# A change to a kernel

A Trainium2 kernel in raw Bass. Each change is traced through the code before it is run; then its result is given, and at the end why.

## The inputs

From the reference program:

~~~python
kernel_name = 'mk_recurrent_d2_jaxref_r8_09d4a2'
~~~

The reference program's inputs, by name, type and shape:

~~~text
L0_attn_x: float32 [1, 1024, 256]
L0_attn_wq: float32 [256, 16, 128]
L0_attn_wk: float32 [256, 16, 128]
L0_attn_wv: float32 [256, 16, 128]
L0_attn_wo: float32 [16, 128, 256]
L0_attn_q_scale: float32 [128]
L0_attn_k_scale: float32 [128]
L0_ffn_router_w: float32 [32, 256]
L0_ffn_e_bias: float32 [32]
L0_ffn_W_gate: float32 [32, 256, 128]
L0_ffn_W_up: float32 [32, 256, 128]
L0_ffn_W_down: float32 [32, 128, 256]
L0_ffn_shared_gate: float32 [256, 256]
L0_ffn_shared_up: float32 [256, 256]
L0_ffn_shared_down: float32 [256, 256]
L1_attn_Wq: float32 [256, 128]
L1_attn_Wk: float32 [256, 128]
L1_attn_Wkg1: float32 [256, 16]
L1_attn_Wkg2: float32 [16, 128]
L1_attn_bkg2: float32 [128]
L1_attn_Wv: float32 [256, 256]
L1_attn_Wg: float32 [256, 256]
L1_attn_bg: float32 [256]
L1_attn_Wo: float32 [256, 256]
L1_attn_ln1_w: float32 [256]
L1_attn_ln2_w: float32 [256]
L1_attn_W1: float32 [256, 704]
L1_attn_W3: float32 [256, 704]
L1_attn_W2: float32 [704, 256]
L1_ffn_router_w: float32 [256, 64]
L1_ffn_router_bias: float32 [64]
L1_ffn_wg: float32 [64, 256, 64]
L1_ffn_wu: float32 [64, 256, 64]
L1_ffn_wd: float32 [64, 64, 256]
L1_ffn_swg: float32 [2, 256, 256]
L1_ffn_swu: float32 [2, 256, 256]
L1_ffn_swd: float32 [2, 256, 256]
~~~

## The kernel

This version passes the check below. Parts that the changes do not touch are left out, as marked.

~~~python
import concourse.bass as bass
import numpy as np
from concourse import mybir
from contextlib import ExitStack
F32 = mybir.dt.float32
F16 = mybir.dt.float16
I32 = mybir.dt.int32
U32 = mybir.dt.uint32
ALU = mybir.AluOpType
ACT = mybir.ActivationFunctionType
AX = mybir.AxisListType
P = 128
T = 1024
NT = T // P
D = 256
DC = D // P
HALF = 512
# ... lines 18 to 23 left out
CAP = int(np.ceil(1.25 * T / E0))
SLOTS = E0 * CAP
ST = SLOTS // P
ROUTE_SCALE = 2.5
IS = 256
# ... lines 29 to 31 left out
HID = 704
# ... lines 33 to 41 left out
        self.engine, self.done, self.count = engine, done, 0
# ... lines 43 to 53 left out
    env.update(ident=ident, ident16=ident16)
    done = env["sem"]("ident_done")
    with nc.Block() as block:
        @block.gpsimd
        def _(pool):
            chain = Chain(pool, done)
            for m in (ident, ident16):
                chain(pool.memset(m[:, :], 0.0))
                chain(pool.affine_select(out=m[:, :], in_=m[:, :], compare_op=ALU.not_equal, fill=1.0,
                                         base=0, pattern=[[-1, P]], channel_multiplier=1))
# ... lines 64 to 69 left out
def mixture_masks(nc, env, sb):
# ... lines 71 to 74 left out
    env.update(ones16=ones16, upper16=upper16, steps=steps, slot_expert=slot_expert)
    done = env["sem"]("masks_done")
    def fill(pool):
# ... lines 78 to 83 left out
        band(pool, chain, slot_expert[:, :, :], 0, [[P, ST], [-CAP, E0]], 1, CAP)
# ... lines 85 to 88 left out
    env.update(spread=spread, gather_h=gather_h)
    done = env["sem"]("head_masks_done")
# ... lines 91 to 95 left out
def layer_norm(nc, env, tag, x, xn, xnT, interleaved=False, loads=None, side=None, stats=None,
               squares=None):
    sem, ident, psum = env["sem"], env["ident"], env["psum"]
    with ExitStack() as local:
        if stats is None:
            raw = local.enter_context(nc.sbuf_tensor(tag + "_stats", [P, NT, 6], F32))
            mv = local.enter_context(nc.sbuf_tensor(tag + "_mv", [P, NT, 2], F32))
# ... lines 103 to 109 left out
        with nc.Block() as block:
# ... lines 111 to 115 left out
            def _(dve):
                if stats is None:
                    for n in range(NT):
                        if n % X_TILES == 0:
                            dve.wait_ge(env["x_loaded"][n // X_TILES], 16)
                        dve.bn_stats(raw[:, n, :], x[:, n, :]).then_inc(stats_done, 1)
                    for n in range(NT):
                        dve.wait_ge(stats_done, n + 1)
                        dve.bn_aggr(mv[:, n, :], raw[:, n, :]).then_inc(mv_done, 1)
                    dve.wait_ge(mv_done, NT)
                dve.tensor_scalar(var[:, :], mv[:, :, 1], LN_EPS, None, ALU.add).then_inc(var_ready, 1)
                dve.wait_ge(std_ready, 1)
                dve.reciprocal(inv[:, :], std[:, :]).then_inc(inv_done, 1)
                dve.wait_ge(inv_done, 1)
                for n in range(NT):
                    dve.tensor_scalar(xn[:, n, :], x[:, n, :], mv[:, n, 0:1], inv[:, n:n + 1],
                                      ALU.subtract, ALU.mult).then_inc(xn_ready, 1)
            @block.scalar
            def _(act):
                act.wait_ge(var_ready, 1)
                act.activation(std[:, :], var[:, :], ACT.Sqrt).then_inc(std_ready, 1)
                for n in range(NT):
                    act.wait_ge(xT_ready, n + 1)
                    act.activation(xnT[:, :, n * P:(n + 1) * P],
                                   psum[:, n % 2, 0:D].rearrange("p (c t) -> p c t", c=DC),
                                   ACT.Copy).then_inc(evac_done, 1)
                    if squares:
                        act.wait_ge(xn_ready, n + 1)
                        squares(act, n)
            @block.tensor
            def _(pe):
                for n in range(NT):
                    pe.wait_ge(xn_ready, n + 1)
                    if n >= 2:
                        pe.wait_ge(evac_done, n - 1)
                    for c in range(DC):
                        channels = xn[:, n, c::DC] if interleaved else xn[:, n, c * P:(c + 1) * P]
                        last = pe.transpose(psum[:, n % 2, c * P:(c + 1) * P], channels, ident[:, :])
                    last.then_inc(xT_ready, 1)
# ... lines 155 to 163 left out
def route0(nc, env, router_w, e_bias):
    sem, psum, ident = env["sem"], env["psum"], env["ident"]
    xnT, ones16, upper16, steps = env["xnT"], env["ones16"], env["upper16"], env["steps"]
    member, wk_h, wk_l, xn_h, xn_l = (env[k] for k in ("member", "wk_h", "wk_l", "xn_h", "xn_l"))
    xg_h, xg_l, w_slot, slot_expert = env["xg_h"], env["xg_l"], env["w_slot"], env["slot_expert"]
    with ExitStack() as local:
# ... lines 170 to 180 left out
        wmask = tmp("wmask", [P, ST, E0])
        IC = IS // P
        w3T = env["shared_wT"]
        w3 = [tmp(f"w{i}", [P, 2, D]) for i in range(3)]
        sg, up = env["shared_silu"], env["shared_up"]
# ... lines 186 to 199 left out
        turned = psum[:, 7, 0:DC * E0].rearrange("p (c e) -> p c e", c=DC)
        ws = psum[:, 6, 0:ST * E0].rearrange("p (s e) -> p s e", s=ST)
# ... lines 202 to 207 left out
        with nc.Block() as block:
            @block.sync
            def _(sp):
                for e in range(EB):
                    load_expert(sp, env, e, e)
                for b in range(2):
                    sp.wait_ge(w_ready, b + 1)
                    load_expert(sp, env, EB + b, b)
                sp.wait_ge(xn_split, 1)
                for n in range(NT):
                    sp.wait_ge(member_ready, n + 1)
                    sp.dma_start_transpose(env["turned"][n], member[:, n, :, :].rearrange("p e c -> p (e c)"))\
                      .then_inc(env["members_turned"], 16)
                for b in range(2, EB):
                    sp.wait_ge(w_ready, b + 1)
                    load_expert(sp, env, EB + b, b)
            @block.tensor
            def _(pe):
                pe.wait_ge(loaded[0], 16)
                for c in range(DC):
                    last = pe.transpose(turned[:, c, :], rw[:, c * P:(c + 1) * P], ident[0:E0, 0:E0])
# ... lines 229 to 243 left out
                def shared_gate_up(step):
                    t, ic = step // IC, step % IC
                    if step >= 2:
                        pe.wait_ge(up_done, step - 1)
                    for j in range(2):
                        for c in range(DC):
                            last = pe.matmul(psum[:, 2 * (step % 2) + j, :], w3T[j][:, c, ic * P:(ic + 1) * P],
                                             xnT[:, c, t * HALF:(t + 1) * HALF], start=(c == 0), stop=(c == DC - 1))
                    last.then_inc(gu_ready, 1)
                for step in range(2 * IC - 1):
                    shared_gate_up(step)
# ... lines 255 to 260 left out
                shared_gate_up(2 * IC - 1)
                pe.wait_ge(up_done, 2 * IC - 1)
                pe.wait_ge(xn_split, 1)
                for n in range(NT):
                    pe.wait_ge(member_ready, n + 1)
                    for c, k, bank in pieces:
                        if n == 0 and bank == 2:
                            pe.wait_ge(up_done, 2 * IC)
# ... lines 269 to 276 left out
                for s in range(ST):
# ... lines 278 to 283 left out
            def _(act):
                act.wait_ge(rwT_ready, 1)
                act.activation(rwT[:, :, :], turned, ACT.Copy).then_inc(rwT_done, 1)
                act.wait_ge(logits_ready, 1)
                act.activation(prob[:, :, :], logits, ACT.Sigmoid).then_inc(prob_ready, 1)
                for i in range(3):
                    act.wait_ge(wT_ready, i + 1)
                    act.activation(w3T[i][:, :, :], psum[:, i, :].rearrange("p (c x) -> p c x", c=2),
                                   ACT.Copy).then_inc(wT_done, 1)
                def weights_high(e):
                    act.wait_ge(env["expert_loaded"][e], 48)
                    act.activation(w_h[e][:, :, :], wf[e][:, :, :], ACT.Copy, scale=WSCALE).then_inc(w_high, 1)
                    act.wait_ge(w_high, 2 * e + 1)
                    act.activation(wf[e][:, :, :], wf[e][:, :, :], ACT.Copy, scale=WSCALE).then_inc(w_high, 1)
                for step in range(2 * IC):
                    act.wait_ge(gu_ready, step + 1)
                    bank = 2 * (step % 2)
                    act.activation(sg[step], psum[:, bank, :], ACT.Silu)
                    act.activation(up[step], psum[:, bank + 1, :], ACT.Copy).then_inc(up_done, 1)
                    weights_high(step)
                for e in range(2 * IC, EB):
                    weights_high(e)
                for i, (c, k, bank) in enumerate(pieces):
                    at, size = cuts[k]
                    act.wait_ge(gathered, i + 1)
                    act.activation(xg_h[:, c, at:at + size], psum[:, bank, 0:size], ACT.Copy).then_inc(xg_done, 1)
            @block.gpsimd
            def _(pool):
                def weights_low(e):
                    pool.wait_ge(w_high, 2 * e + 2)
                    pool.tensor_tensor(w_l[e][:, :, :], wf[e][:, :, :], w_h[e][:, :, :], ALU.subtract).then_inc(w_ready, 1)
                xn = env["xn"]
                pool.tensor_copy(xn_h[:, :, :], xn[:, :, :]).then_inc(high_done, 1)
                pool.wait_ge(high_done, 1)
                pool.tensor_tensor(xn_l[:, :, :], xn[:, :, :], xn_h[:, :, :], ALU.subtract).then_inc(xn_split, 1)
                pool.wait_ge(dve_done, MAXIMA)
                weights_low(0)
                pool.wait_ge(dve_done, REPLACED)
                weights_low(1)
                pool.wait_ge(member_ready, NT)
                for e in range(2, EB):
                    weights_low(e)
            @block.vector
            def _(dve):
# ... lines 328 to 330 left out
                chain(dve.tensor_tensor(sc[:, :, :], prob[:, :, :], bcast(bias[:, :], 1, NT), ALU.add))
# ... lines 332 to 334 left out
                chain(dve.tensor_tensor(sums[:, :, :], hi2[:, :, :], lo2[:, :, :], ALU.add))
                chain(dve.tensor_tensor(lo2[:, :, 0], hi2[:, :, 0], hi2[:, :, 1], ALU.add))
# ... lines 337 to 344 left out
                chain(dve.tensor_scalar(es[:, :, 0:E0], es[:, :, 0:E0], 0.0, None, ALU.add))
# ... lines 346 to 349 left out
                chain(dve.tensor_scalar(wsum[:, :], wsum[:, :], 1e-20, None, ALU.add))
# ... lines 351 to 354 left out
                chain(dve.scalar_tensor_tensor(keep[:, :, :], pos, float(CAP), sel[:, :, :], ALU.is_lt, ALU.mult))
                chain(dve.scalar_tensor_tensor(place[:, :, :], pos, 1.0, keep[:, :, :], ALU.add, ALU.mult))
# ... lines 357 to 359 left out
                for n in range(NT):
                    dve.tensor_tensor(member[:, n, :, :], bcast(place[:, n, :], 2, CAP),
# ... lines 362 to 366 left out
                dve.wait_ge(ws_ready, 1)
                dve.tensor_tensor(wmask[:, :, :], ws, slot_expert[:, :, :], ALU.mult).then_inc(wm_done, 1)
                dve.wait_ge(wm_done, 1)
                dve.reduce_sum(w_slot[:, :], wmask[:, :, :], AX.X).then_inc(wm_done, 1)
EB = 8
def load_expert(sp, env, e, b):
    w_gate, w_up, w_down = env["expert_weights"]
    wf, loaded = env["wf"][b], env["expert_loaded"][b]
    for j, src in enumerate((w_gate, w_up)):
        sp.dma_start(wf[:, DC * j:DC * (j + 1), :].rearrange("p c i -> p (c i)"),
                     src[bass.ds(e, 1), :, :].rearrange("o (p c) i -> p (o c i)", p=P)).then_inc(loaded, 16)
    sp.dma_start(wf[:, 2 * DC:, :].rearrange("p c d -> p (c d)"),
                 w_down[bass.ds(e, 1), :, :].rearrange("o i d -> (o i) d")).then_inc(loaded, 16)
def experts0(nc, env):
    sem, psum, xg_h, xg_l, yT, wf, loaded = (env[k] for k in ("sem", "psum", "xg_h", "xg_l", "yT", "wf", "expert_loaded"))
    w_h, w_l, w_ready = (env[k] for k in ("w_h", "w_l", "w_ready"))
    with ExitStack() as local:
        def tmp(name, shape, dt=F32):
            return local.enter_context(nc.sbuf_tensor("e0_" + name, shape, dt))
        BANKS = 4
        sg, hf = ([tmp(f"{n}{b}", [P, CAP]) for b in range(BANKS)] for n in ("sg", "hf"))
# ... lines 388 to 393 stand in the diff
                    e = at - late
                    if 0 <= e < (E0 - EB if prepares else E0):
                        do(e // EB, e % EB)
        with nc.Block() as block:
            @block.sync
            def _(sp):
                for e in range(2 * EB, E0):
                    sp.wait_ge(w_ready, e - EB + 1)
                    load_expert(sp, env, e, e % EB)
            @block.tensor
            def _(pe):
                def gate_up(i, b):
                    pe.wait_ge(w_ready, EB * i + b + 1)
                    slots = bass.ds((EB * i + b) * CAP, CAP)
                    for j in range(2):
                        out = psum[:, b % BANKS, j * CAP:(j + 1) * CAP]
                        for c in range(DC):
                            wh, wl = w_h[b][:, DC * j + c, :], w_l[b][:, DC * j + c, :]
                            pe.matmul(out, wh, xg_h[:, c, slots], start=(c == 0), stop=False)
                            pe.matmul(out, wh, xg_l[:, c, slots], start=False, stop=False)
                            last = pe.matmul(out, wl, xg_h[:, c, slots], start=False, stop=(c == DC - 1))
                    last.then_inc(gu_ready, 1)
                def down(i, b):
# ... lines 417 to 429 stand in the diff
                    act.wait_ge(gu_ready, EB * i + b + 1)
                    act.activation(sg[b % BANKS][:, :], psum[:, b % BANKS, 0:CAP], ACT.Silu,
                                   scale=1.0 / WSCALE).then_inc(silu_done, 1)
                def hidden_high(i, b):
                    act.wait_ge(h_ready, EB * i + b + 1)
                    act.activation(h_h[b % BANKS][:, :], hf[b % BANKS][:, :], ACT.Copy).then_inc(hh_ready, 1)
                def next_high(i, b):
# ... lines 437 to 443 stand in the diff
                    dve.wait_ge(silu_done, EB * i + b + 1)
                    dve.scalar_tensor_tensor(hf[b % BANKS][:, :], psum[:, b % BANKS, CAP:2 * CAP], 1.0 / WSCALE,
                                             sg[b % BANKS][:, :], ALU.mult, ALU.mult).then_inc(h_ready, 1)
                def hidden_low(i, b):
                    dve.wait_ge(hh_ready, EB * i + b + 1)
                    dve.tensor_tensor(h_l[b % BANKS][:, :], hf[b % BANKS][:, :], h_h[b % BANKS][:, :],
                                      ALU.subtract).then_inc(hl_ready, 1)
# ... lines 451 to 457 stand in the diff
                    dve.scalar_tensor_tensor(w_l[b][:, :, :], wf[b][:, :, :], WSCALE, w_h[b][:, :, :],
                                             ALU.mult, ALU.subtract).then_inc(w_ready, 1)
# ... lines 460 to 483 stand in the diff
                env["head_weights"].split_first(pool)
            @block.tensor
            def _(pe):
                def turn_rows(s):
                    if s >= 2:
                        pe.wait_ge(yl_done, s - 1)
                    for c in range(DC):
                        last = pe.transpose(psum[:, s % 2, c * P:(c + 1) * P], yT[:, c, s * P:(s + 1) * P], ident[:, :])
                    last.then_inc(y_ready, 1)
# ... lines 493 to 504 stand in the diff
                for s in range(ST):
                    if s + 2 < ST:
                        turn_rows(s + 2)
# ... lines 508 to 521 stand in the diff
                    act.wait_ge(o_done, n + 1)
                    act.activation(gate0[:, n, :], gate0[:, n, :], ACT.Silu)
            @block.vector
            def _(dve):
                for s in range(ST):
                    dve.wait_ge(y_ready, s + 1)
                    dve.tensor_scalar(yw_h[:, s, :], psum[:, s % 2, 0:D], w_slot[:, s:s + 1], None,
                                      ALU.mult).then_inc(yh_done, 1)
                    dve.wait_ge(yh_done, s + 1)
                    dve.scalar_tensor_tensor(yw_l[:, s, :], psum[:, s % 2, 0:D], w_slot[:, s:s + 1], yw_h[:, s, :],
# ... lines 532 to 538 stand in the diff
        def tmp(name, shape, dt=F32):
            return local.enter_context(nc.sbuf_tensor(name, shape, dt))
        env["fill_masks"] = mixture_masks(nc, env, tmp)
        env["member"] = tmp("member", [P, NT, E0, CAP], F16)
        env["wk_h"], env["wk_l"] = tmp("wk_h", [P, NT, E0], F16), tmp("wk_l", [P, NT, E0], F16)
        env["yT"] = tmp("yT", [P, DC, SLOTS])
        env["w_slot"] = tmp("w_slot", [P, ST])
        env["shared_weights"] = [w["L0_ffn_shared_" + k] for k in ("gate", "up", "down")]
        env["shared_wT"] = [tmp(f"shared_wT{i}", [P, 2, D]) for i in range(3)]
        env["shared_hT"] = tmp("shared_hT", [P, IS // P, T])
        xn_h, xn_l = tmp("xn_h", [P, NT, D], F16), tmp("xn_l", [P, NT, D], F16)
        env["xn_h"], env["xn_l"] = xn_h, xn_l
        with ExitStack() as experts:
            def part(name, shape, dt=F32):
                return experts.enter_context(nc.sbuf_tensor(name, shape, dt))
            env["xg_h"], env["xg_l"] = part("xg_h", [P, DC, SLOTS], F16), part("xg_l", [P, DC, SLOTS], F16)
            env["wf"] = [part(f"wf{b}", [P, 3 * DC, P]) for b in range(EB)]
            env["w_h"], env["w_l"] = ([part(f"w{x}{b}", [P, 3 * DC, P], F16) for b in range(EB)] for x in "hl")
            env["members_turned"] = env["sem"]("members_turned")
            env["w_high"], env["w_ready"] = env["sem"]("e0_wh"), env["sem"]("e0_w")
            env["expert_loaded"] = [env["sem"](f"expert_loaded{b}") for b in range(EB)]
            env["expert_weights"] = [w["L0_ffn_" + k] for k in ("W_gate", "W_up", "W_down")]
            silu = nc.alloc_sbuf_tensor_at("r0_sg", [P, 2 * IS // P, HALF], F32, offset=203 * 1024)
            env["shared_silu"] = [silu[:, step, :] for step in range(2 * IS // P)]
            env["shared_up"] = [half[:, c, :].bitcast(F32) for half in (env["xT_h"], env["xT_l"]) for c in range(DC)]
            late = nc.alloc_sbuf_tensor_at("c0_turned", [P, NT - IN_XN, ST, P], F16, offset=211 * 1024)
            rows = env["xn"][:, :, :].rearrange("p n d -> p (n d)").bitcast(F16)
            env["turned"] = [rows[:, n * SLOTS:(n + 1) * SLOTS].rearrange("p (s t) -> p s t", t=P) for n in range(IN_XN)] \
# ... lines 567 to 572 left out
        sem = env["sem"]
# ... lines 574 to 609 left out
        sem = env["sem"]
# ... lines 611 to 670 left out
def attention0(nc, env, w):
    sem, psum, ident = env["sem"], env["psum"], env["ident"]
# ... lines 673 to 680 left out
    VB, PB = 3, 3
# ... lines 682 to 721 left out
    with ExitStack() as local:
# ... lines 723 to 738 left out
        pT = [tmp(f"pT{g}", [P, KT, 2, HALF], F16) for g in range(2)]
# ... lines 740 to 742 left out
        turned = [sem(f"a0_tu{b}") for b in range(PB)]
        (scale_ready, made, high_done, low_done, ss_ready, var_ready, pow_ready, r_ready, qkn_ready, s_ready, max_ready,
         exp_ready, part_ready, share_ready, p_high, p_low, pv_ready, o_high, o_low) = (
            sem("a0_" + s) for s in (
                "sc", "mu", "hi", "lo", "ss", "vr", "pw", "rr", "qn", "s", "mx", "ex", "pa", "sh", "ph", "pl", "pv", "oh", "ol"))
# ... lines 748 to 758 left out
        def tile_high(act, t, m):
            i = QT * t + m
            act.wait_ge(share_ready, i + 1)
            if i >= PB:
                act.wait_ge(turned[i % PB], 16 * (i // PB))
            act.activation(halves[i % PB][:, :, 0, :], ex[m % 2][:, :].rearrange("p (k q) -> p k q", q=P), ACT.Copy,
# ... lines 765 to 770 left out
        def turn_tile(sp, t, m):
# ... lines 772 to 775 left out
            sp.dma_start_transpose(pT[g][:, :, :, cols].rearrange("p k a q -> p (k a) q"),
                                   halves[i % PB][:, :, :, :].rearrange("p k a q -> p (k a q)")).then_inc(turned[i % PB], 16)
        def wait_turned(engine, t, g):
            for i in range(QT * t + 4 * g, QT * t + 4 * g + 4):
                engine.wait_ge(turned[i % PB], 16 * (i // PB + 1))
        def high_outputs(act, t, g):
            act.wait_ge(pv_ready, 2 * t + g + 1)
            act.activation(oT_h[:, t, g * HALF:(g + 1) * HALF], psum[:, O_BANKS[g], :], ACT.Copy, scale=1.0 / PROB).then_inc(o_high, 1)
        def low_outputs(dve, t, g):
            dve.wait_ge(o_high, 2 * t + g + 1)
            low, high = (x[:, t, g * HALF:(g + 1) * HALF] for x in (oT_l, oT_h))
# ... lines 787 to 794 left out
        with nc.Block() as block:
            @block.sync
            def _(sp):
                def load(h):
                    sp.wait_ge(w_ready, h - 1)
                    weights.load(sp, h, h % 2)
                for i, name in enumerate(("L0_attn_q_scale", "L0_attn_k_scale")):
                    sp.dma_start(scales[:, i:i + 1], w[name].rearrange("(p a) -> p a", a=1)).then_inc(scale_loaded[i], 16)
                load(2)
                for k in range(2):
                    later.load(sp, k)
                for t in range(H):
                    turn_tile(sp, t, 0)
                    if t + 3 < H:
                        load(t + 3)
                    turn_tile(sp, t, 1)
                    if t > 0:
                        later.store(sp, t - 1)
                    if 0 < t < later.CHUNKS - 1:
                        later.load(sp, t + 1)
                    turn_tile(sp, t, 2)
                    if t == H - 1:
                        sp.wait_ge(ss_ready, 2 * H)
                        sp.wait_ge(made, unit_count(H - 2, ("side", 1, NS - 1)))
                        later.wait_stored(sp, later.WO_CHUNKS)
                        for part, dst in enumerate(env["wo_halves"]):
                            sp.dma_start(dst.rearrange("p h e -> p (h e)"), env["split_rest"][:, part, 0:H * D])\
                              .then_inc(wo_loaded, 16)
                    for m in range(3, QT):
                        turn_tile(sp, t, m)
                sp.wait_ge(wo_loaded, 32)
# ... lines 826 to 856 left out
            def _(pe):
# ... lines 858 to 872 left out
                def side(t, unit, r):
# ... lines 874 to 885 left out
                    else:
# ... lines 887 to 891 left out
                        for k in range(tiles):
                            n = g * tiles + k
                            dst = out[:, k * cols:(k + 1) * cols]
                            for c in range(DC):
                                xh, xl = (x[:, c, n * P:(n + 1) * P] for x in (xT_h, xT_l))
# ... lines 897 to 901 left out
                def scores(t, m, b, turned):
                    if m == 0:
                        pe.wait_ge(low_done, turned)
# ... lines 905 to 950 left out
            def _(act):
                def side(t, unit, r):
# ... lines 953 to 958 left out
                    if kind == "qk":
# ... lines 960 to 963 left out
                        act.activation(qk[:, two, :, :].rearrange("p n j d -> p (n j d)"), bank, ACT.Copy).then_inc(high_done, 1)
                    elif kind == "turn":
# ... lines 966 to 969 left out
                        act.activation(qkT_h[b][:, j, cols], bank, ACT.Copy, scale=qk_scale[:, j:j + 1]).then_inc(high_done, 1)
# ... lines 971 to 1002 left out
            def _(dve):
                def squares(u, half, copied):
# ... lines 1005 to 1011 left out
                    dve.tensor_scalar(ss[:, cols], ss[:, cols], 1.0 / HD, RMS_EPS0 * WSCALE * WSCALE, ALU.mult,
                                      ALU.add).then_inc(var_ready, 1)
# ... lines 1014 to 1034 left out
                def shares(t, m):
                    dve.wait_ge(exp_ready, QT * t + m + 1)
                    dve.tensor_scalar(part[:, m:m + 1], total[:, m:m + 1], 1.0 / PROB, 0.0, ALU.mult, ALU.add).then_inc(part_ready, 1)
# ... lines 1038 to 1070 left out
class Router1:
    def __init__(self, nc, env, w, keep):
        sem, self.psum = env["sem"], env["psum"]
# ... lines 1074 to 1124 left out
        for out, pattern, base, step in ((self.main_place, [[P, E1]], OVER * P + 1, 0), (self.experts, [[1, E1]], 0, 0), (self.rank, [[0, 1]], 0, 1),
                                         (self.reach, [[0, 1]], P - 1 - SLOTS1, P)):
# ... lines 1127 to 1160 left out
    def find_slots(self, dve):
# ... lines 1162 to 1170 left out
        dve.tensor_scalar(self.slot[:, :, :], self.best_key[:, :, 0:K1], -1.0, None, ALU.add).then_inc(self.slot_ready, 1)
    def find_windows(self, dve):
        chain, some = self.chain, slice(0, OVER)
        start1 = self.start1[some, :]
        extra, extra_upto, before, mine, part = (
            x[:, :] for x in (self.extra, self.extra_upto, self.extra_before, self.mine, self.part))
# ... lines 1177 to 1183 left out
        extra_upto, before = self.extra_upto[some, :], self.extra_before[some, :]
# ... lines 1185 to 1189 left out
        dve.tensor_scalar(self.extra_offset[:, :], self.found[:, 0:1], float(SLOTS1), None, ALU.add).then_inc(self.table_ready, 1)
# ... lines 1191 to 1193 left out
        dve.tensor_scalar(self.main_offset[:, :], self.start1[0:1, :], -1.0, None, ALU.add).then_inc(self.table_ready, 1)
# ... lines 1195 to 1228 left out
class Shared1:
    QUARTERS = SH1 // P
    def __init__(self, nc, env, w, keep):
        sem = env["sem"]
        self.psum, self.xT_h, self.xT_l = env["psum"], env["xT_h"], env["xT_l"]
# ... lines 1234 to 1236 left out
        (self.gu_ready, self.silu_done, self.up_done, self.h_ready, self.hh_ready, self.hl_ready, self.y_ready, self.y_done) = (
            sem("s1_" + s) for s in ("gu", "si", "up", "h", "hh", "hl", "y", "yd"))
# ... lines 1239 to 1243 left out
    def gate_up(self, pe, k):
# ... lines 1245 to 1258 left out
    def silu(self, act, k):
# ... lines 1260 to 1264 left out
        act.activation(self.up[half][:, :], self.psum[:, 5, :], ACT.Copy, scale=1.0 / WSCALE).then_inc(self.up_done, 1)
    def hidden(self, pool, k):
        pool.wait_ge(self.silu_done, k + 1)
        pool.wait_ge(self.up_done, k + 1)
        pool.tensor_tensor(self.up[k % 2][:, :], self.sg[k % 2][:, :], self.up[k % 2][:, :], ALU.mult).then_inc(self.h_ready, 1)
    def high(self, act, k):
        act.wait_ge(self.h_ready, k + 1)
        act.activation(self.h_h[k][:, :], self.up[k % 2][:, :], ACT.Copy).then_inc(self.hh_ready, 1)
# ... lines 1273 to 1277 left out
    def down(self, pe, n):
        pe.wait_ge(self.hl_ready, 2 * self.QUARTERS)
        if n >= 4:
            pe.wait_ge(self.y_done, n - 3)
# ... lines 1282 to 1289 left out
        last.then_inc(self.y_ready, 1)
    def down_done(self, act, n, out):
        act.wait_ge(self.y_ready, n + 1)
        act.activation(out[:, n, :], self.down_slot(n), ACT.Copy, scale=1.0 / WSCALE).then_inc(self.y_done, 1)
class Blocks1:
# ... lines 1295 to 1298 left out
        self.psum, self.table, self.xTs = env["psum"], router.table, xTs
        self.gu_src, self.dn_src = [w["L1_ffn_" + k] for k in ("wg", "wu")], w["L1_ffn_wd"]
        self.y_dram = nc.dram_tensor("block_outputs", [WINDOWS * P, D], F32, kind="Internal").ap()
        sem = env["sem"]
# ... lines 1303 to 1308 left out
        self.laid, self.gu_ready, self.silu_ready, self.h_ready, self.y_ready, self.y_done = (
            sem("e1_" + s) for s in ("la", "gu", "si", "h", "y", "yd"))
# ... lines 1311 to 1327 left out
    def load(self, sp, q):
# ... lines 1329 to 1332 left out
        if q >= self.DOWN:
            sp.wait_ge(self.y_ready, q - self.DOWN + 1)
# ... lines 1335 to 1365 left out
    def gate_up(self, pe, q):
        b, out, at = q % self.LAID, self.gate_bank(q), self.at[q]
        pe.wait_ge(self.laid, 2 * (q + 1))
        if q >= 2:
            pe.wait_ge(self.h_ready, q - 1)
# ... lines 1371 to 1375 left out
    def down(self, pe, q):
        b, k = q % self.DOWN, q % self.HIDDEN
        pe.wait_ge(self.dn_loaded[b], self.loads(q, self.DOWN, 1))
        pe.wait_ge(self.h_ready, q + 1)
        if q:
            pe.wait_ge(self.y_done, q)
# ... lines 1382 to 1384 left out
        last.then_inc(self.y_ready, 1)
    def silu(self, act, q):
        k = q % self.HIDDEN
        act.wait_ge(self.gu_ready, q + 1)
        if q >= self.HIDDEN:
            act.wait_ge(self.h_ready, q - self.HIDDEN + 1)
        act.activation(self.sg[k][F1:2 * F1, :], self.gate_bank(q)[0:F1, 0:2 * P], ACT.Silu).then_inc(self.silu_ready, 1)
    def outputs(self, act, q):
        i, kind = q // 3, q % 3
        b, stored = i % 2, (self.extra_stored if kind == 2 else self.main_stored)
        act.wait_ge(self.y_ready, q + 1)
# ... lines 1396 to 1398 left out
        act.activation(dst, self.psum[:, 2:4, 0:D], ACT.Copy).then_inc(self.y_done, 1)
    def store(self, act, q):
        i, kind = q // 3, q % 3
        b = i % 2
        act.wait_ge(self.y_done, q + 1)
# ... lines 1404 to 1411 left out
    def hidden(self, dve, q):
        k = q % self.HIDDEN
        dve.wait_ge(self.silu_ready, q + 1)
        if q >= self.HIDDEN:
            dve.wait_ge(self.y_ready, q - self.HIDDEN + 1)
# ... lines 1417 to 1420 left out
        last.then_inc(self.h_ready, 1)
def gated_linear_attention(nc, env, w, out):
    sem, psum, ident, ident16, x = env["sem"], env["psum"], env["ident"], env["ident16"], env["x"]
# ... lines 1424 to 1487 left out
    (y_ready, gated_ready, x_ready, stats_done, mv_done, var_ready, std_ready, inv_done, xn_ready, ms_done, rt_done, inv2_done, xr_ready,
     t_ready, xnT_done, xT_high, xT_done, xT_low) = (
        sem("p1_" + s) for s in ("y", "gt", "x", "st", "mv", "va", "sd", "iv", "xn", "ms", "rt", "i2", "xr", "t", "et", "eh", "ex", "el"))
    oT_h, oT_l, gate0, mv = env["oT_h"], env["oT_l"], env["gate0"], env["x1_stats"]
# ... lines 1492 to 1514 left out
    with nc.Block() as block:
        @block.sync
        def _(sp):
            split_stored(sp)
            for i, name in enumerate(("L1_attn_ln1_w", "L1_attn_ln2_w")):
                sp.dma_start(ln[:, i, :], w[name].rearrange("(c p) -> p c", p=P), allow_slow_non_contiguous=True).then_inc(ln_loaded[i], 16)
            for i, (dst, src) in enumerate(loads):
                sp.dma_start(dst[:, :, :], src.rearrange("(c p) n -> p c n", p=P)).then_inc(w_loaded[i], 16)
            router.load(sp)
            sp.dma_start(wg2[:, :], w["L1_attn_Wkg2"]).then_inc(w_loaded[5], 16)
            sp.dma_start(bg2[:, :], w["L1_attn_bkg2"].rearrange("(p a) -> p a", a=1)).then_inc(w_loaded[6], 16)
            sp.dma_start(bg[:, :], w["L1_attn_bg"].rearrange("(a n) -> a n", a=1)).then_inc(w_loaded[7], 16)
            sp.wait_ge(y_ready, NT)
            shared.load(sp)
            router.store_table(sp)
            sp.wait_ge(xs_stored, 16 * NT * K1)
            sp.wait_ge(g_ready, NT // 2)
            for i in range(ROW_BUFFERS):
                load_rows(sp, i)
            sp.wait_ge(o_step, STEPS // 2)
            sp.wait_ge(router.table_loaded, 16)
            for q in range(blocks.RAW):
                blocks.load(sp, q)
        @block.gpsimd
        def _(pool):
            split_stored(pool)
            router.masks(pool)
            fill_head_masks(pool)
            pool.wait_ge(w_loaded[3], 16)
            for c in range(DC):
                pool.tensor_copy(wv_dh[:, c, :].rearrange("p (c d h) -> p c d h", c=2, d=8),
                                 wv[:, c, :].rearrange("p (h c d) -> p c d h", c=2, d=8)).then_inc(wv_ready, 1)
            pool.wait_ge(xn_ready, NT)
            pool.wait_ge(router.slot_ready, 1)
            for i in range(NT * K1):
                scatter(pool, i)
        @block.tensor
        def _(pe):
            def project(n):
# ... lines 1554 to 1563 left out
                last.then_inc(y_ready, 1)
# ... lines 1565 to 1686 left out
        def _(act):
# ... lines 1688 to 1690 left out
            def turned(n):
# ... lines 1692 to 1694 left out
                if n == 0:
                    act.wait_ge(y_ready, 1)
                act.activation(env["xT_h"][:, :, cols], src, ACT.Copy).then_inc(xT_high, 1)
                act.activation(xnT[:, :, cols], src, ACT.Copy).then_inc(xnT_done, 1)
# ... lines 1699 to 1704 left out
            def middle_out(half):
                act.wait_ge(mid_ready, half + 1)
                act.activation(mid[:, half * HALF:(half + 1) * HALF], psum[0:G1, half, :], ACT.Copy).then_inc(mid_done, 1)
# ... lines 1708 to 1733 left out
            act.activation(qT[:, :], two(2), ACT.Copy).then_inc(qk_done, 1)
# ... lines 1735 to 1740 left out
            act.activation(kT[:, :], two(4), ACT.Copy, scale=float(GV) ** -0.5).then_inc(qk_done, 1)
            act.wait_ge(v_ready, 1)
            act.activation(v_h[:, 0, :], two(2), ACT.Copy).then_inc(vh_done, 1)
# ... lines 1744 to 1747 left out
            act.activation(v_h[:, 1, :], two(6), ACT.Copy).then_inc(vh_done, 1)
# ... lines 1749 to 1752 left out
            for cv in range(2):
                act.wait_ge(o_step, 8 * (cv + 1))
                act.activation(oT[:, cv, :], two(4 + 2 * cv), ACT.Copy).then_inc(oT_done, 1)
        @block.vector
        def _(dve):
# ... lines 1758 to 1763 left out
            def gate(n):
                dve.wait_ge(y_ready, n + 1)
# ... lines 1766 to 1769 left out
            def add_up(n):
                dve.wait_ge(gated_ready, n + 1)
                dve.tensor_tensor(x[:, n, :], x[:, n, :], gated[n % 2][:, :], ALU.add).then_inc(x_ready, 1)
            def variance(n):
# ... lines 1774 to 1778 left out
                dve.tensor_scalar(ln_var[:, n:n + 1], mv[:, n, 1:2], LN_EPS, None, ALU.add).then_inc(var_ready, 1)
# ... lines 1780 to 1786 left out
            def mean_square(n):
                one = slice(n, n + 1)
                dve.wait_ge(squares_done[0], n + 1)
                dve.tensor_scalar(ms[:, one], ms[:, one], 1.0 / D, RMS_EPS1, ALU.mult, ALU.add).then_inc(ms_done, 1)
# ... lines 1791 to 1822 left out
            for s in range(STEPS):
# ... lines 1824 to 1834 left out
                dve.tensor_tensor_scan(state[s % 2][:, :], dec[:, :], kv[s % 2][:, :], 0.0, ALU.mult, ALU.add).then_inc(st_ready, 1)
# ... lines 1836 to 1845 left out
    t3_ready, o_done = sem("g3_t"), sem("g3_o")
    big = ogT[:, :, :].rearrange("p c t -> p (c t)").rearrange("p (h d) -> p h d", d=GV)
    dve_done, sq_done, rt_done, og_ready, t_ready, evac, y_ready, s_done = (
# ... lines 1849 to 1871 left out
    with nc.Block() as block:
        @block.vector
        def _(dve):
            chain = Chain(dve, dve_done)
            def turned(i):
# ... lines 1877 to 1879 left out
            def add_residual(n):
                dve.wait_ge(y_ready, n + 1)
                dve.tensor_tensor(s1[:, n, :], side_bank(n), xn[:, n, :], ALU.add).then_inc(s_done, 1)
# ... lines 1883 to 1890 left out
            def head_norm(step, half):
                tiles, heads = slice(half * NT // 2, (half + 1) * NT // 2), slice(half * NT * GH // 2, (half + 1) * NT * GH // 2)
                part, squares = oh[:, heads, :], big[:, heads, :]
                if step == 0:
                    dve.wait_ge(o_done, NT // 2 * (half + 1))
# ... lines 1896 to 1911 left out
            def side(q):
# ... lines 1913 to 1926 left out
                if q == TURN2 - 4:
                    dve.wait_ge(squares_done[1], NT)
                    dve.tensor_scalar(ms[:, :], ms[:, :], 1.0 / D, RMS_EPS1, ALU.mult, ALU.add).then_inc(ms2_done, 1)
# ... lines 1930 to 1943 left out
        def _(sp):
            sp.wait_ge(router.table_loaded, 16)
            for i in range(ROW_BUFFERS, ROW_BLOCKS):
                sp.wait_ge(rows_turned, i - ROW_BUFFERS + 1)
                load_rows(sp, i)
            for q in range(blocks.RAW, PAIRS):
                blocks.load(sp, q)
                if q == WO_AT:
                    sp.dma_start(wo[:, :, :], w["L1_attn_Wo"].rearrange("(c p) n -> p c n", p=P)).then_inc(wo_loaded, 16)
        @block.gpsimd
        def _(pool):
            pool.memset(xTs[:, :, SLOTS1:], 0.0).then_inc(tail_done, 1)
            for q in range(PAIRS):
                blocks.lay(pool, q)
                k, behind = (q - 6) // GATE_EVERY, (q - 6) % GATE_EVERY
                if 0 <= k < SHARED_HALVES and behind == 0:
                    shared.hidden(pool, k)
                if 1 <= k <= SHARED_HALVES and behind == 0:
                    shared.low(pool, k - 1)
        @block.scalar
        def _(act):
            def out_turned(n):
                act.wait_ge(t3_ready, n + 1)
                act.activation(o[:, n, :].rearrange("p (h c d) -> p c d h", c=2, d=8),
                               psum[:, 4 + n % 2, 0:D].rearrange("p (c d h) -> p c d h", c=2, d=8), ACT.Copy).then_inc(o_done, 1)
            def turned(i):
# ... lines 1970 to 1972 left out
            def gated_turned(n):
                act.wait_ge(t_ready, n + 1)
                act.activation(ogT[:, :, tokens_of(n)], spare(n).rearrange("p (c t) -> p c t", c=DC),
                               ACT.Copy).then_inc(evac, 1)
# ... lines 1977 to 2016 left out
            for q in range(PAIRS):
# ... lines 2018 to 2023 left out
                if q == MLP_AT[0]:
                    act.wait_ge(y_ready, NT)
# ... lines 2026 to 2033 left out
        def _(pe):
            def turn_state(n):
                if n >= 2:
                    pe.wait_ge(o_done, n - 1)
# ... lines 2038 to 2056 left out
            def product(n):
# ... lines 2058 to 2065 left out
                last.then_inc(y_ready, 1)
            def turn_normed(n):
                pe.wait_ge(x2r_ready, n + 1)
                if n < 4:
                    pe.wait_ge(shared.y_done, n + 5)
# ... lines 2071 to 2075 left out
            def side(q):
                if q % GATE_EVERY == 0 and q // GATE_EVERY < SHARED_HALVES:
                    if q == 0:
                        pe.wait_ge(o_done, NT)
# ... lines 2080 to 2121 left out
    gu_ready, silu_done, h_ready, hh_ready, hl_ready, y_ready, y_done = (
        sem("m1_" + s) for s in ("gu", "si", "h", "hh", "hl", "y", "yd"))
    with nc.Block() as block:
        steps = [(f, half) for f in range(FT) for half in range(2)]
        @block.sync
        def _(sp):
            tokens = out.rearrange("(n p) d -> p n d", p=P)
            for at in range(0, NT, OUT_TILES):
                sp.wait_ge(x_ready, at + OUT_TILES)
                sp.dma_start(tokens[:, at:at + OUT_TILES, :], x[:, at:at + OUT_TILES, :]).then_inc(out_stored[at // OUT_TILES], 16)
            for done in out_stored:
                sp.wait_ge(done, 16)
        @block.gpsimd
        def _(pool):
            blocks.wait_stored(pool)
            for i in range(NT * K1):
                two, behind = i // 2, i - 2 * len(steps) - 2
                if i % 2 == 0 and 1 <= two <= len(steps):
                    pool.wait_ge(gu_ready, two)
                elif behind >= 0 and behind % 3 == 0:
                    pool.wait_ge(y_ready, behind // 3 + 1)
                gather(pool, i)
        @block.tensor
        def _(pe):
            def weights_of(part):
                whole, up, down = mlp[:, part, :], DC * HID, 2 * DC * HID
# ... lines 2148 to 2151 left out
            for s, (f, half) in enumerate(steps):
                rows = min(P, HID - f * P)
                if s >= 2:
                    pe.wait_ge(h_ready, s - 1)
# ... lines 2156 to 2164 left out
            for n in range(NT):
                if n == NT // 2:
                    pe.wait_ge(hl_ready, len(steps))
                if n >= 4:
                    pe.wait_ge(y_done, n - 3)
# ... lines 2170 to 2176 left out
                last.then_inc(y_ready, 1)
        @block.scalar
        def _(act):
            def silu(s, rows):
                act.wait_ge(gu_ready, s + 1)
                if s >= 2:
                    act.wait_ge(h_ready, s - 1)
                act.activation(sg[0:rows, s % 2, :], psum[0:rows, 2 * (s % 2), :], ACT.Silu,
                               scale=1.0 / WSCALE).then_inc(silu_done, 1)
            for s, (f, half) in enumerate(steps):
                rows = min(P, HID - f * P)
                silu(s, rows)
                act.wait_ge(h_ready, s + 1)
                act.activation(hT_h[0:rows, f, half * HALF:(half + 1) * HALF], hf[0:rows, s % 2, :],
                               ACT.Copy).then_inc(hh_ready, 1)
            for n in range(NT):
                act.wait_ge(mixed, K1 * (n + 1))
                act.activation(mix[:, n, :], mix[:, n, :], ACT.Silu).then_inc(gate_ready, 1)
        @block.vector
        def _(dve):
            TAKES = (4, 6, 8, 10, 11)
            def take(n):
                dve.wait_ge(gathered[n], 16 * K1)
                for k in range(K1):
                    if k:
                        dve.wait_ge(mixed, K1 * n + k)
                    dve.scalar_tensor_tensor(mix[:, n, :], yg[:, n, k, :], share[:, n, k:k + 1], mix[:, n, :],
                                             ALU.mult, ALU.add).then_inc(mixed, 1)
            for s, (f, half) in enumerate(steps):
# ... lines 2206 to 2209 left out
                dve.scalar_tensor_tensor(hf[0:rows, s % 2, :], psum[0:rows, 2 * (s % 2) + 1, :], 1.0 / WSCALE,
                                         sg[0:rows, s % 2, :], ALU.mult, ALU.mult).then_inc(h_ready, 1)
# ... lines 2212 to 2216 left out
            def product(n):
                dve.wait_ge(gate_ready, n + 1)
                dve.wait_ge(y_done, n + 1)
# ... lines 2220 to 2222 left out
            def add(n):
                dve.wait_ge(p_ready, n + 1)
                dve.tensor_tensor(x[:, n, :], x[:, n, :], prod[n % 2][:, :], ALU.add).then_inc(x_ready, 1)
            for n in range(NT):
                if n + len(TAKES) < NT:
                    take(n + len(TAKES))
                dve.wait_ge(y_ready, n + 1)
                dve.scalar_tensor_tensor(s1[:, n, :], psum[:, 4 + n % 4, 0:D], 1.0 / WSCALE, s1[:, n, :],
                                         ALU.mult, ALU.add).then_inc(y_done, 1)
# ... lines 2232 to 2243 left out
        def sem(name):
            in_use.append(nc.alloc_semaphore(name=name))
            return in_use[-1]
        env = {"sem": sem, "sb": sb}
        env["psum"] = ctx.enter_context(nc.psum_tensor("psum", [P, 8, HALF], F32))
# ... lines 2249 to 2253 left out
            def _(sp):
                tokens = w["L0_attn_x"][0].rearrange("(n p) d -> p n d", p=P)
                for i, loaded in enumerate(x_loaded):
                    tiles = slice(i * X_TILES, (i + 1) * X_TILES)
                    sp.dma_start(x[:, tiles, :], tokens[:, tiles, :]).then_inc(loaded, 16)
# ... lines 2259 to 2298 left out
~~~

## The check

Each version is built for the chip and then run in the instruction-level simulator with its race detector on. The run must end, and the outputs must be finite and agree with the reference within bounds. A version can fail by a data race, a semaphore race, a deadlock, NaN or inf, wrong values, a read of memory that it has not written, or a refusal by the build. The simulator fills memory that was never written with NaN and refuses most reads of bytes that still belong to an earlier tile. The race detector takes semaphore waits and drains, with what follows from them, as order. Queue order serves between TensorE's matmuls and transposes, except in the row-tile case below; on another engine it does not order a compute instruction's write after an earlier compute instruction's read, whatever the distance. It also counts as data races, when nothing orders them, two engines on one PSUM bank and 32-partition quadrant, reads included; two matmuls from different row tiles of one tiling mode into one bank and quadrant; and two Pool instructions in which different Q7 cores both read or both write the same 16 partitions, the cores being counted from each operand's start partition. A wait on an engine's compute instruction covers its earlier compute instructions. Most reads of SBUF or PSUM bytes last written under another tensor's name are refused, padding included.

## Change 1, to the kernel above

~~~diff
--- before.py
+++ after.py
@@ -388,6 +388,17 @@
         h_h, h_l = ([tmp(f"{n}{b}", [P, CAP], F16) for b in range(BANKS)] for n in ("hh", "hl"))
         wh_ready, gu_ready, silu_done, h_ready, hh_ready, hl_ready, y_ready, y_done = (
             sem("e0_" + s) for s in ("nwh", "gu", "si", "h", "hh", "hl", "y", "yd"))
+        shared_h, shared_ready, shared_done = (sem("e0_" + s) for s in ("sh", "sr", "sd"))
+        gate0, hT, w3T = (env[k] for k in ("gate0", "shared_hT", "shared_wT"))
+        IC, SHARED_FROM = IS // P, 8
+        def out_place(b):
+            k = b % BANKS
+            return psum[:, BANKS + k // 2, (k % 2) * DC * CAP:(k % 2 + 1) * DC * CAP]
+        def shared_bank(n):
+            return psum[:, BANKS + 2 + n % 2, 0:D]
+        def shared_tile(e):
+            n, odd = divmod(e - SHARED_FROM, 2)
+            return n if e >= SHARED_FROM and not odd and n < NT else None
         def rounds(*jobs):
             for at in range(E0 + max(late for late, _, _ in jobs)):
                 for late, do, prepares in jobs:
@@ -417,13 +428,25 @@
                     pe.wait_ge(hl_ready, EB * i + b + 1)
                     hh, hl = h_h[b % BANKS][:, :], h_l[b % BANKS][:, :]
                     for c in range(DC):
-                        out = psum[:, BANKS + b % BANKS, c * CAP:(c + 1) * CAP]
+                        out = out_place(b)[:, c * CAP:(c + 1) * CAP]
                         wh, wl = w_h[b][:, 2 * DC + c, :], w_l[b][:, 2 * DC + c, :]
                         pe.matmul(out, wh, hh, start=True, stop=False)
                         pe.matmul(out, wh, hl, start=False, stop=False)
                         last = pe.matmul(out, wl, hh, start=False, stop=True)
                     last.then_inc(y_ready, 1)
-                rounds((3, down, False), (0, gate_up, False))
+                def shared_down(i, b):
+                    n = shared_tile(EB * i + b)
+                    if n is None:
+                        return
+                    if n == 0:
+                        pe.wait_ge(shared_h, 2 * IC)
+                    if n >= 2:
+                        pe.wait_ge(shared_done, n - 1)
+                    for ic in range(IC):
+                        last = pe.matmul(shared_bank(n), hT[:, ic, n * P:(n + 1) * P], w3T[2][:, ic, :],
+                                         start=(ic == 0), stop=(ic == IC - 1))
+                    last.then_inc(shared_ready, 1)
+                rounds((3, down, False), (0, gate_up, False), (0, shared_down, False))
             @block.scalar
             def _(act):
                 def silu(i, b):
@@ -437,7 +460,19 @@
                     act.wait_ge(y_ready, EB * i + b + 1)
                     act.wait_ge(loaded[b], 48 * i + 96)
                     act.activation(w_h[b][:, :, :], wf[b][:, :, :], ACT.Copy, scale=WSCALE).then_inc(wh_ready, 1)
-                rounds((0, silu, False), (3, next_high, True), (0, hidden_high, False))
+                def shared_copy(i, b):
+                    n = shared_tile(EB * i + b)
+                    if n is None:
+                        return
+                    act.wait_ge(shared_ready, n + 1)
+                    act.activation(gate0[:, n, :], shared_bank(n), ACT.Copy).then_inc(shared_done, 1)
+                rounds((0, silu, False), (3, next_high, True), (0, hidden_high, False), (1, shared_copy, False))
+            @block.gpsimd
+            def _(pool):
+                for step in range(2 * IC):
+                    t, ic = step // IC, step % IC
+                    pool.tensor_tensor(hT[:, ic, t * HALF:(t + 1) * HALF], env["shared_up"][step], env["shared_silu"][step],
+                                       ALU.mult).then_inc(shared_h, 1)
             @block.vector
             def _(dve):
                 def hidden(i, b):
@@ -451,7 +486,7 @@
                 def outputs(i, b):
                     dve.wait_ge(y_ready, EB * i + b + 1)
                     dve.tensor_scalar(yT[:, :, bass.ds((EB * i + b) * CAP, CAP)],
-                                      psum[:, BANKS + b % BANKS, 0:DC * CAP].rearrange("p (c s) -> p c s", c=DC),
+                                      out_place(b).rearrange("p (c s) -> p c s", c=DC),
                                       1.0 / WSCALE, None, ALU.mult).then_inc(y_done, 1)
                 def next_low(i, b):
                     dve.wait_ge(wh_ready, EB * i + b + 1)
@@ -460,24 +495,18 @@
                 rounds((0, hidden, False), (3, next_low, True), (0, hidden_low, False), (3, outputs, False))
 def combine0(nc, env):
     sem, psum, ident = (env[k] for k in ("sem", "psum", "ident"))
-    turned, yT, w_slot, gate0, hT, w3T = (env[k] for k in ("turned", "yT", "w_slot", "gate0", "shared_hT", "shared_wT"))
-    IC = IS // P
+    turned, yT, w_slot, gate0 = (env[k] for k in ("turned", "yT", "w_slot", "gate0"))
     with ExitStack() as local:
         def tmp(name, shape, dt=F32):
             return local.enter_context(nc.sbuf_tensor("c0_" + name, shape, dt))
         yw_h, yw_l = tmp("yw_h", [P, ST, D], F16), tmp("yw_l", [P, ST, D], F16)
-        y_ready, yh_done, yl_done, o_ready, o_done, x_high, h_ready = (
-            sem("c1_" + s) for s in ("y", "yh", "yl", "o", "od", "xh", "h"))
+        y_ready, yh_done, yl_done, o_ready, o_done, x_high = (
+            sem("c1_" + s) for s in ("y", "yh", "yl", "o", "od", "xh"))
         with nc.Block() as block:
             block.sync(env["head_weights"].load_first)
             @block.gpsimd
             def _(pool):
-                for step in range(2 * IC):
-                    t, ic = step // IC, step % IC
-                    pool.tensor_tensor(hT[:, ic, t * HALF:(t + 1) * HALF], env["shared_up"][step], env["shared_silu"][step],
-                                       ALU.mult).then_inc(h_ready, 1)
                 high, low, whole = env["xT_h"], env["xT_l"], env["xnT"]
-                pool.wait_ge(h_ready, 2 * IC)
                 pool.tensor_copy(high[:, :, :], whole[:, :, :]).then_inc(x_high, 1)
                 pool.wait_ge(x_high, 1)
                 pool.tensor_tensor(low[:, :, :], whole[:, :, :], high[:, :, :], ALU.subtract)
@@ -493,12 +522,9 @@
                 def summed(n, s):
                     out = psum[:, 4 + n % 2, 0:D]
                     pe.matmul(out, turned[n][:, s, :], yw_h[:, s, :], start=(s == 0), stop=False)
-                    pe.matmul(out, turned[n][:, s, :], yw_l[:, s, :], start=False, stop=False)
-                def shared_down(n):
-                    for ic in range(IC):
-                        last = pe.matmul(psum[:, 4 + n % 2, 0:D], hT[:, ic, n * P:(n + 1) * P], w3T[2][:, ic, :],
-                                         start=False, stop=(ic == IC - 1))
-                    last.then_inc(o_ready, 1)
+                    last = pe.matmul(out, turned[n][:, s, :], yw_l[:, s, :], start=False, stop=(s == ST - 1))
+                    if s == ST - 1:
+                        last.then_inc(o_ready, 1)
                 turn_rows(0)
                 turn_rows(1)
                 pe.wait_ge(env["members_turned"], 16 * NT)
@@ -508,14 +534,10 @@
                     pe.wait_ge(yl_done, s + 1)
                     for n in range(2):
                         summed(n, s)
-                pe.wait_ge(h_ready, 2 * IC)
-                shared_down(0)
-                shared_down(1)
                 for n in range(2, NT):
                     pe.wait_ge(o_done, n - 1)
                     for s in range(ST):
                         summed(n, s)
-                    shared_down(n)
             @block.scalar
             def _(act):
                 for n in range(NT):
@@ -532,7 +554,7 @@
                                              ALU.mult, ALU.subtract).then_inc(yl_done, 1)
                 for n in range(NT):
                     dve.wait_ge(o_ready, n + 1)
-                    dve.tensor_copy(gate0[:, n, :], psum[:, 4 + n % 2, 0:D]).then_inc(o_done, 1)
+                    dve.tensor_tensor(gate0[:, n, :], psum[:, 4 + n % 2, 0:D], gate0[:, n, :], ALU.add).then_inc(o_done, 1)
 IN_XN = 3
 def mixture0(nc, env, w):
     with ExitStack() as local:
~~~

### Trace

1. The hunks in order.
 - Hunk 1: three new semaphores (`e0_sh`, `e0_sr`, `e0_sd`). `out_place(b)` uses bank `BANKS + k // 2`, column half `k % 2`. `shared_bank(n)` uses bank 6 or 7, and `shared_tile(e)` maps expert rounds to token tiles.
 - Hunk 2: `down` writes `out_place(b)` instead of bank `BANKS + b % BANKS`. A new `shared_down` on TensorE writes banks 6/7.
 - Hunk 3: `shared_copy` on ScalarE moves `shared_bank(n)` to `gate0[:, n, :]`. A new Pool body forms `hT` and increments `shared_h`.
 - Hunk 4: `outputs` on VectorE reads `out_place(b)`.
 - Hunks 5 to 8 (`combine0`): the `hT` product, `h_ready` and `shared_down` go. `o_ready` moves to the last `yw_l` matmul, and the final VectorE copy becomes an add with `gate0`.

2. Sizes. `E0` is left out. `SLOTS = E0 * CAP` and `CAP = ceil(1.25 * 1024 / E0)`; with 32 experts CAP is 40 and ST is 10, and `psum[:, 6, 0:ST * E0]` is 320 columns, inside a bank. The value 32 serves for illustration. `DC * CAP` is then 80, so `out_place` takes columns 0:80 for k = 0 and 2, and 80:160 for k = 1 and 3. Experts 0 and 1 share bank 4, 2 and 3 share bank 5, 4 and 5 share bank 4 again. All operands stay inside one bank. The pairing itself does not depend on the value of CAP.

3. Does `start=True` in one half spoil the other half? The Trainium skill's PSUM page states that a first matmul clears the written bits of the whole bank over the written quadrants, but not the data. `down(1)` clears bits over columns 0:80, whose group closed with `stop=True` in `down(0)`. Within one `down`, chunk c = 0 is finished before chunk c = 1 starts. No open group is cut. The values hold, so this suspicion closes.

4. Who holds a bank while it is written? The same page counts TensorE writing and VectorE reading one bank and quadrant at once as a collision, even at disjoint columns. Before the change, experts e and e + 1 had separate banks; now they may share one. The question is whether `down(1)` is ordered against `outputs(0)`.

 The waits in `down` are one line: `pe.wait_ge(hl_ready, EB * i + b + 1)`. It has no wait on `y_done`, which `outputs` increments.

 VectorE's list is `(0, hidden), (3, next_low), (0, hidden_low), (3, outputs)`. By rounds:
 - round 0: hidden(0), hidden_low(0);
 - round 1: hidden(1), hidden_low(1);
 - round 2: hidden(2), hidden_low(2);
 - round 3: hidden(3), next_low(0), hidden_low(3), outputs(0);
 - round 4: hidden(4), next_low(1), hidden_low(4), outputs(1).

 So outputs(0) stands after the fourth `hl_ready` increment and before the fifth. A wait for `hl_ready >= 5` covers it; a wait for 4 or less does not.

5. TensorE's list is `(3, down), (0, gate_up), (0, shared_down)`. Round 3: down(0) waits `hl_ready >= 1`, then gate_up(3). Round 4: down(1) waits `hl_ready >= 2`, then gate_up(4). The value 2 comes from hidden_low(1), in VectorE's round 1, two rounds before outputs(0).

 Between down(0) and down(1) lies only gate_up(3), whose wait is `pe.wait_ge(w_ready, 4)`. `w_ready` reaches 8 through Pool's `weights_low` over `EB` = 8 in `route0`, so it says nothing of outputs(0). `shared_tile(3)` and `shared_tile(4)` are None, so `shared_down` adds no wait there.

6. Is the opposite order forced, outputs(0) after down(1)? Its wait is `dve.wait_ge(y_ready, 1)`, met by down(0). Its neighbours ahead: hidden(3) needs `silu_done` 4, hence gate_up(3). next_low(0) needs `wh_ready` 1, hence `next_high(0)`, which waits `y_ready` 1. hidden_low(3) needs `hh_ready` 4. ScalarE's round 3 needs gate_up(3) and down(0), and nothing from down(1): `y_ready` 2 is first waited for by next_high(1) in round 4. So neither direction is ordered.

 In time, down(1) is free to go as gate_up(3) finishes. outputs(0) also lies behind gate_up(3), through SiLU, hidden and hidden_low. Both sit on bank 4, partitions 0 to 127. They are unordered in bank 4.

7. A middle trip, e = 4: down(4) waits `hl_ready >= 5`, covering outputs(0), which was enough when only e - 4 used the bank. Now outputs(1) also reads bank 4, and it follows hidden_low(4); the wait does not cover it. For e = 9, down(9) waits `hl_ready >= 10`, covering outputs up to 5, while outputs(8) reads bank 4. The gate_up(11) between them waits `w_ready >= 12`, from next_low(3), also too early. With 32 experts, at the last pair down(31) waits for 32 and covers outputs up to 27, while outputs(30) reads the same bank 5. The fault recurs through the loop.

8. The other places. Shared banks: n = 0 at e = 8 uses bank 6, n = 1 at e = 10 uses bank 7. n = 2 at e = 12 waits `shared_done >= 1`, which is the copy of bank 6. `shared_copy` waits `shared_ready >= n + 1`. Bank reuse is ordered, and `outputs` no longer touches banks 6 and 7. With 32 experts the last tile is n = 7 at e = 22, inside the loop.

9. Can the shared work deadlock? The wait for n = 2 needs shared_copy for e = 8 in ScalarE's round 9. Ahead of it are silu(9), next_high(6) and hidden_high(9), needing gate_up(9) and down(6), both issued by TensorE in its round 9. TensorE's block comes in round 12. No cycle.

10. Pool writes `hT` before `shared_h` reaches 4 (2 * IC with IC = 2), and shared_down(0) waits for 4. `shared_up` and `shared_silu` were written in `route0`. Pool's operands are all SBUF and start alike. In `combine0` the add reads `gate0[:, n, :]`, written by ScalarE in the experts block; one PSUM input and one SBUF input is legal. `o_ready` falls on `s == ST - 1`, once per n, for n = 0, 1 and the later tiles alike, so the counts hold. Where `gate0` is allocated is left out; nothing printed contradicts it.

11. Weighing: the shared path and `combine0` trace clean, and the packed arithmetic is right. The packing of two experts into one bank leaves TensorE's down(e + 1) unordered with VectorE's outputs(e), starting at experts 0 and 1 in bank 4. No wait on any schedule orders them. The forecast is a data race in PSUM, met early in the experts block.

Verdict before the run: it fails with a data race (chance of passing: 4 in 100).

### Result

The version failed with a data race.

~~~text
PsumBankConflict: PSUM bank conflict (core 0): DVE READ(psum) and the earlier PE WRITE(psum) both use PSUM bank 4, partitions 0-31, and nothing orders them: the earlier instruction is PE instruction #414 and engine DVE is only synchronized with PE instructions through #408.
Prior Instruction I-1062 :  PE Matmult out=[dt.float32@psum_set+2168:[[4096, 128], [1, 40]]] in=[dt.float16@e0_hh1_set:[[40, 128], [1, 40]], dt.float16@wl1_set+640:[[768, 128], [1, 128]]] start_tensor_calc=False stop_tensor_calc=True tile_size=(128, 128) tile_position=(0, 0)  update:S[e0_y]++1
Current Instruction I-1905 : DVE TensorScalarPtr wait:S[e0_y]>=1 out=[dt.float32@yT_set:[[2560, 128], [1280, 2], [1, 40]]] in=[dt.float32@psum_set+2048:[[4096, 128], [1, 80]], 0.015625] op0=AluOpType.mult reverse0=False op1=AluOpType.bypass reverse1=False apply_transpose=False is_tensor_scalar_addr=False is_scalar_tensor_tensor=False is_tensor_tensor_scan=False negate_second_output=False  update:S[e0_yd]++1
~~~

## Trying a fix

Steps 4 to 6 found it. PE #414 (`wl1`, columns from byte 2168) is the last matmul of down(1); the DVE read at byte 2048 is outputs(0), ordered only through #408, down(0). In `down`, a `y_done` wait for all earlier outputs covers both sharing distances, one and four.

~~~diff
--- before.py
+++ after.py
@@ -427,4 +427,6 @@
                 def down(i, b):
                     pe.wait_ge(hl_ready, EB * i + b + 1)
+                    if EB * i + b:
+                        pe.wait_ge(y_done, EB * i + b)
                     hh, hl = h_h[b % BANKS][:, :], h_l[b % BANKS][:, :]
                     for c in range(DC):
~~~

With e = EB * i + b, the wait for `y_done` e puts down(e) behind outputs(e - 1) and all before it. In round e + 3 it needs VectorE's round e + 2, whose hidden needs gate_up(e + 2), issued earlier by TensorE, so no cycle appears. Each expert increments `y_done` once, so the counts hold. What remains is a second fault hidden by the first, most likely where left-out `gate0` storage is now written earlier. Chance of passing: 88 in 100.

The patched version passed the check.

The patched version passed in the simulator and was not run on a chip. The wait orders more than needed: for even e, the latest earlier reader of the bank is outputs(e - 3), yet `down` waits for outputs(e - 1), giving up that overlap. The try misreads "#408, down(0)", since the code fits gate_up(3); "byte 2168" and "byte 2048" count elements; "one and four" omits distances three and five, also covered.

## Why change 1 failed

The rule, in the check's text and on the Trainium skill's PSUM page, goes by bank and quadrant, so disjoint columns do not help. The former `BANKS + b % BANKS` reused a bank after four experts, and down(e)'s wait for hidden_low(e) covered outputs(e - 4), issued a round earlier. A chip is exposed too: the page reports `PSUM_COLLISION` and wrong data for the reader; whether these two overlap in time was not run.

The trace in hindsight. Step 4 found the gap, and steps 5 and 6 decided it by tracing both orders; they hold. Step 2 took 32 experts for illustration because `E0` is left out; the message's 40-column output and `yT` rows of 2560 elements confirm CAP 40, SLOTS 1280 and hence 32. Step 10 left the allocation of `gate0` open; the failing run does not settle it, but the patched version keeps that use of `gate0` and passes the simulator. The later pairs in step 7 follow from the same waits, though the message reports only the first.

To carry over. When outputs of neighbouring loop trips are packed into one PSUM bank, recount whether the writer's existing wait covers the latest reader of any part of that bank in the quadrants written, not only the reader of the same columns.
